# A change to a kernel

A Trainium2 kernel in raw Bass. Each change is traced through the code before it is run; then its result is given, and at the end why.

## The inputs

From the reference program:

~~~python
kernel_name = 'mk_conv_attn_hybrid_d2_conv_nchw512_r4_dbc99f'
~~~

The reference program's inputs, by name, type and shape:

~~~text
x: float32 [16, 128, 28, 28]
L0_conv_dw_w: float32 [128, 1, 3, 3]
L0_conv_dw_b: float32 [128]
L0_conv_bn1_g: float32 [128]
L0_conv_bn1_b: float32 [128]
L0_conv_bn1_m: float32 [128]
L0_conv_bn1_v: float32 [128]
L0_conv_pw_w: float32 [128, 128, 1, 1]
L0_conv_pw_b: float32 [128]
L0_conv_bn2_g: float32 [128]
L0_conv_bn2_b: float32 [128]
L0_conv_bn2_m: float32 [128]
L0_conv_bn2_v: float32 [128]
L1_attn_Wq: float32 [128, 128]
L1_attn_Wk: float32 [128, 128]
L1_attn_Wv: float32 [128, 128]
L1_ffn_Wr: float32 [128, 8]
L1_ffn_W1: float32 [8, 128, 512]
L1_ffn_b1: float32 [8, 512]
L1_ffn_W2: float32 [8, 512, 128]
L1_ffn_b2: float32 [8, 128]
~~~

## The kernel

This version passes the check below. Parts that the changes do not touch are left out, as marked.

~~~python
from contextlib import ExitStack
import concourse.bass as bass
from concourse import mybir
F32 = mybir.dt.float32
F16 = mybir.dt.float16
BF16 = mybir.dt.bfloat16
I32 = mybir.dt.int32
U32 = mybir.dt.uint32
ALU = mybir.AluOpType
ACT = mybir.ActivationFunctionType
AX = mybir.AxisListType
P = 128
IMAGES, SIDE = 16, 28
L = SIDE * SIDE
HALF = L // 2
TOKENS = IMAGES * L
TT, NT = 112, 7
PAD = SIDE + 2
TAPS = 9
EPS = 1e-5
GROUP = 4
DW_THRESH, PW_THRESH = 4.0, 0.001
Q_THRESH, K_THRESH, V_THRESH = 0.25, 0.25, 0.3
E, HID = 8, 512
FC = HID // P
WSCALE = 64.0
TILE = 256
REGION = TOKENS + TILE
TILES = (2 * TOKENS + E * (TILE - 1)) // TILE
LEAST_TILES = 2 * TOKENS // TILE
XROWS = E * REGION + (TILES - LEAST_TILES + 1) * TILE
ROW = 2 * P + 6
SKIP = 1.0e6
MAXT = TOKENS // TILE + 1
BANK = 512
DEEP = 4
LOOP_END = (TILES - 3) // DEEP
POOL_CONSTS = 25
W_LOADS = 18
CHANNEL_PARAMETERS = ("dw_b", "pw_b", "bn1_g", "bn1_b", "bn1_m", "bn1_v", "bn2_g", "bn2_b", "bn2_m", "bn2_v")
GN = 2 * NT
LOGITS = NT * P
NORMS = 2 * NT + 1
STEPS = IMAGES + 4
LOOP_FROM, LOOP_TO = 6, IMAGES - 2
SUM_PARTS = 7
DVE_STEPS = {"x": 4, "norm": 7, "z": 16}
def build(nc, a, out):
    xs = nc.dram_tensor("dispatched_rows", (XROWS, ROW // 2), U32, kind="Internal").ap()
    ys = nc.dram_tensor("expert_rows", (2 * TOKENS, P), F32, kind="Internal").ap()
    x_img = a["x"].rearrange("b c h w -> b c (h w)")
    out_img = out.rearrange("b c h w -> b c (h w)")
    with ExitStack() as ctx:
        def sb(name, shape, dt):
            return ctx.enter_context(nc.sbuf_tensor(name, shape, dt))
        def sem(name):
            return ctx.enter_context(nc.semaphore(name))
        psum = [ctx.enter_context(nc.psum_tensor(f"pair_{n}", [P, 2 * BANK], F32)) for n in "abcd"]
        pa, pb, pc, pd = psum
        ident = sb("ident", [P, P], F32)
        ident16 = sb("ident16", [P, P], F16)
        group_avg = sb("group_avg", [P, P], F32)
        before = sb("before", [P, P], BF16)
# ... lines 64 to 66 left out
        w_t = sb("w_t", [P, 4, P], F32)
        chan = sb("chan", [P, 10], F32)
        dw_w = sb("dw_w", [P, TAPS], F32)
        dw64 = sb("dw64", [P, TAPS], F32)
        tap_diag = sb("tap_diag", [P, 2, TAPS, P], F16)
        bn = sb("bn", [P, 2, 8], F32)
        wr = sb("wr", [P, E], F32)
        wr_c = sb("wr_c", [P, E], F32)
        avg_all = sb("avg_all", [P, P], F32)
        w1 = sb("w1", [P, 2, E * HID], F16)
# ... lines 77 to 84 left out
        xb_x1 = sb("xb_x1", [P, 4 * L], F32)
        xb = xb_x1[:, 0:2 * L].rearrange("p (u l) -> p u l", u=2)
        x1 = xb_x1[:, 2 * L:4 * L].rearrange("p (u l) -> p u l", u=2)
        xn64 = sb("xn64", [P, L], F32)
        padx = sb("padx", [P, 2, 2, PAD, PAD], F16)
        h1 = sb("h1", [P, L], F32)
        h2 = sb("h2", [P, L], F32)
        gs = sb("gs", [P, 32], F32)
        gst = sb("gst", [P, 12], F32)
        pw_masked = sb("pw_masked", [P, P], F32)
        st = sb("st", [TT, 2 * NT * 6], F32)
        ln = sb("ln", [TT, 5, 2 * NT], F32)
        var = sb("var", [P, NORMS], F32)
        root = sb("root", [P, NORMS], F32)
        newt = sb("newt", [P, 2, NORMS], F32)
        rstd = sb("rstd", [P, NORMS], F32)
        shift = sb("shift", [P, NORMS], F32)
# ... lines 102 to 106 left out
        sv = sb("sv", [TT, NT * P], BF16)
# ... lines 108 to 140 left out
        o = w2_place[:, 2 * NT * P:2 * NT * P + 2 * L].rearrange("p (u l) -> p u l", u=2)
        S = {n: sem(n) for n in (
            "w_loaded", "pool_const", "w_turned", "w_copied", "consts_ready", "bn_var", "bn_root",
            "dve_taps", "taps_ready", "dve_set", "b2_split", "b2_moved",
            "x_loaded_0", "x_loaded_1", "again_0", "again_1", "gstat_ready", "gmean_ready", "gvar_ready", "xn_ready", "xhi_ready", "xlo_ready", "conv_ready",
            "h1_ready", "pwm_ready", "pw_ready", "h2_ready", "x1_ready",
            "stats1_ready", "stats2_ready", "var_ready", "root_ready", "norm_ready",
            "t1_ready", "xn1_ready", "xnt_ready", "xt_ready",
            "q_ready", "k_ready", "v_ready", "sq_ready", "sk_ready", "sv_ready",
# ... lines 150 to 160 left out
        PAIRS = IMAGES // 2
        def some(value):
            return not (isinstance(value, int) and value <= 0)
        class Step:
            def __init__(self, k, j, u):
                self.k, self.j, self.u = k, j, u
            def image(self, d):
                if isinstance(self.k, int) and not 0 <= self.k - d < IMAGES:
                    return None
                return self.k - d, self.j + (self.u - d) // 2, (self.u - d) % 2
# ... lines 171 to 178 left out
        def tiles(eng, group):
            group(0, 0, DEEP)
            with eng.Fori(1, LOOP_END) as n:
                group(DEEP * n, n, DEEP)
            for t in range(DEEP * LOOP_END, TILES, DEEP):
                group(t, t // DEEP, min(DEEP, TILES - t))
        def table(engine, entries, t, count, most):
            if isinstance(t, int):
                count = min(count, TILES - t)
            return nc.values_load_multi_w_load_instructions(
                entries[0:1, bass.ds(t, count)], engines=[engine], min_val=0, max_val=most,
                skip_runtime_bounds_check_because="VectorE has bounded every entry of the tables")[1]
        def later(t, n, u, d):
            if isinstance(t, int) and t + d >= TILES:
                return None
            return t + d, n + (u + d) // DEEP, (u + d) % DEEP
# ... lines 195 to 215 left out
            def body(step):
                j = step.j
                if step.u == 0 and step.image(0):
                    if some(2 * j):
                        sp.wait_ge(S["w_lo_ready"], 2 * j)
                    sp.dma_start(w_stage[:, 0, :], a["L1_ffn_W1"][bass.ds(j, 1)].rearrange("a d h -> d (a h)")).then_inc(S["stage_loaded"], 16)
                    sp.dma_start(w_stage[:, 1, :].rearrange("p (f d) -> p f d", f=FC),
                                 a["L1_ffn_W2"][bass.ds(j, 1)].rearrange("a (f p) d -> p (a f) d", p=P)).then_inc(S["stage_loaded"], 16)
                if step.image(3):
                    i, _, u = step.image(3)
                    sp.wait_ge(S["t2_ready"], i + 1)
                    sp.dma_start(t2_all[:, bass.ds(i * L, L)], t2[:, u, :]).then_inc(S[f"t2_kept_{u}"], 16)
                    if not isinstance(i, int) or i + 2 < IMAGES:
                        sp.dma_start(x1[:, u, :], x_img[bass.ds(i + 2, 1)].rearrange("a c l -> c (a l)")).then_inc(S[f"again_{u}"], 16)
                if step.image(0) and (not isinstance(step.k, int) or step.k + 2 < IMAGES):
                    i, _, u = step.image(0)
                    sp.wait_ge(S["xn_ready"], i + 1)
                    sp.dma_start(xb[:, u, :], x_img[bass.ds(i + 2, 1)].rearrange("a c l -> c (a l)")).then_inc(S[f"x_loaded_{u}"], 16)
# ... lines 234 to 260 left out
            def load_y(i, j, u):
                if some(i - 1):
                    sp.wait_ge(S["ysum_ready"], i - 1)
                sp.dma_start(yl[:, u, :, :, :].rearrange("p t k d -> p t (k d)"),
                             y_img[bass.ds(i, 1)].rearrange("a p t d -> p (a t) d")).then_inc(S[f"yl_loaded_{u}"], 16)
# ... lines 266 to 271 left out
        def _(pool):
            G = nc.gpsimd
            done = [0]
            def const(ins):
                done[0] += 1
                ins.then_inc(S["pool_const"], 1)
            def settle():
                pool.wait_ge(S["pool_const"], done[0])
# ... lines 280 to 313 left out
            G.memset(pad_rows[:, :, 2 * P + 2:ROW].bitcast(F32), 0.0).then_inc(S["pad_ready"], 1)
            def gate(name, value):
                pool.wait_ge(S[name], value)
                pool.sem_inc(S["gates"], 1)
            rows_end = pool.to_reg(XROWS - 1)
            table_end = pool.to_reg(2 * TOKENS - 1)
            def body(step):
                if step.image(0):
                    i, _, u = step.image(0)
                    gate("xhi_ready", i + 1)
                    G.tensor_tensor(padx[:, 1, u, 1:1 + SIDE, 1:1 + SIDE], xn64[:, :].rearrange("p (h w) -> p h w", w=SIDE),
                                    padx[:, 0, u, 1:1 + SIDE, 1:1 + SIDE], ALU.subtract).then_inc(S["xlo_ready"], 1)
                if not step.image(4):
                    return
                i, j, u = step.image(4)
                pool.wait_ge(S["hi_ready"], i + 1)
                G.tensor_tensor(rows[:, u, :, P:2 * P], xf[:, :, :], rows[:, u, :, 0:P], ALU.subtract).then_inc(S["lo_ready"], 1)
                gate("lo_ready", i + 1)
                gate("rows_ready", i + 1)
                for t in range(NT):
                    for k in range(2):
                        pool.indirect_dma_start(
                            xs, bass.IndirectOffsetOnAxis(ap=pos[:, u, t, k:k + 1].bitcast(U32), axis=0),
                            rows[:, u, t, :].bitcast(U32), None, bounds_check=rows_end, oob_is_err=False).then_inc(S[f"sent_{u}"], 16)
            steps(pool, body)
            def store_tiles(t0, n, count):
                for u in range(count):
                    gate("y_copied", t0 + u + 1)
                    for s in range(2):
                        pool.indirect_dma_start(
                            ys, bass.IndirectOffsetOnAxis(ap=dest[:, u, s:s + 1].bitcast(U32), axis=0),
                            y[:, u, s, :], None, bounds_check=table_end, oob_is_err=False).then_inc(S[f"stored_{u}"], 16)
            tiles(pool, store_tiles)
        @block.tensor
        def _(pe):
            T = nc.tensor
# ... lines 350 to 353 left out
            last.then_inc(S["w_turned"], 1)
            T.transpose(pb[:, 0:E * FC], b1_raw[:, :], ident[0:E * FC, 0:E * FC]).then_inc(S["w_turned"], 1)
            T.matmul(pc[:, 0:E], avg_all[:], wr[:], start=True, stop=True).then_inc(S["w_turned"], 1)
            pe.wait_ge(S["w_copied"], 3)
            def group_mean(i):
                if some(i - 2):
                    pe.wait_ge(S["sk_ready"], i - 2)
                pe.wait_ge(S["gstat_ready"], i + 1)
                T.matmul(pc[:, 0:2], group_avg[:], gs[:, 8:10], start=True, stop=True).then_inc(S["gmean_ready"], 1)
            def conv(i, u, first, end):
                if first == 0:
                    if some(i):
                        pe.wait_ge(S["h2_ready"], i)
                    pe.wait_ge(S["taps_ready"], 1)
                    pe.wait_ge(S["xhi_ready"], i + 1)
                    pe.wait_ge(S["xlo_ready"], i + 1)
                for p in range(first, end):
                    tap, h = p // 2, p % 2
                    ky, kx = tap // 3, tap % 3
                    for m, (wp, xp) in enumerate(((0, 0), (0, 1), (1, 0))):
                        last = T.matmul(pa[:, h * BANK:h * BANK + HALF], tap_diag[:, wp, tap, :],
                                        padx[:, xp, u, ky + 14 * h:ky + 14 * h + 14, kx:kx + SIDE],
                                        start=(tap == 0 and m == 0), stop=(tap == TAPS - 1 and m == 2))
                if end == 2 * TAPS:
                    last.then_inc(S["conv_ready"], 1)
            def pointwise(i):
                pe.wait_ge(S["pwm_ready"], i + 1)
                pe.wait_ge(S["h1_ready"], i + 1)
                for h in range(2):
                    last = T.matmul(pa[:, h * BANK:h * BANK + HALF], pw_masked[:], h1[:, h * HALF:(h + 1) * HALF], start=True, stop=True)
                last.then_inc(S["pw_ready"], 1)
            def turn_x1(i, u):
                if some(NT * i - 1):
                    pe.wait_ge(S["seen_ready"], NT * i - 1)
                if some(i):
                    pe.wait_ge(S["xt_ready"], i)
                pe.wait_ge(S["x1_ready"], i + 1)
                for t in range(NT):
                    last = T.transpose(pb[0:TT, t * P:(t + 1) * P], x1[:, u, t * TT:(t + 1) * TT], ident[:])
                last.then_inc(S["t1_ready"], 1)
            def turn_xn(i):
                pe.wait_ge(S["xn1_ready"], i + 1)
                for t in range(NT):
                    last = T.transpose(pb[:, t * P:t * P + TT], xn[:, t, :], ident[0:TT, 0:TT])
                last.then_inc(S["xnt_ready"], 1)
            def project(i, w, ready):
                for c0, c1 in ((0, BANK), (BANK, L)):
                    last = T.matmul(pc[:, c0:c1], w_t[:, w, :], xt[:, c0:c1], start=True, stop=True)
                last.then_inc(S[ready], 1)
            def queries(step, i):
                if some(i):
                    pe.wait_ge(S["t2_ready"], i)
                if step.image(0):
                    pe.wait_ge(S["gvar_ready"], i + 3)
                pe.wait_ge(S["xt_ready"], i + 1)
                project(i, 0, "q_ready")
            def keys(i):
                pe.wait_ge(S["sq_ready"], i + 1)
                project(i, 1, "k_ready")
            def values(i):
                for t in range(NT):
                    last = T.matmul(pb[0:TT, t * P:(t + 1) * P], xt[:, t * TT:(t + 1) * TT], w_t[:, 2, :], start=True, stop=True)
                last.then_inc(S["v_ready"], 1)
# ... lines 417 to 466 left out
            def body(step):
                norm, cnv, add, att, moe = (step.image(d) for d in range(5))
                if norm:
                    group_mean(norm[0])
                if att:
                    scores(att[0], (0, 1, 2))
                if cnv:
                    conv(cnv[0], cnv[2], 0, 1)
                if att:
                    scores(att[0], (3,))
                if cnv:
                    conv(cnv[0], cnv[2], 1, 2)
                if att:
                    scores(att[0], (4,))
                if cnv:
                    conv(cnv[0], cnv[2], 2, 3)
                if att:
                    scores(att[0], (5, 6))
                if add:
                    turn_x1(add[0], add[2])
                if moe:
                    turn_t2(moe[0], moe[2])
                if cnv:
                    conv(cnv[0], cnv[2], 3, 6)
                if att:
                    attend(step, att[0])
                if cnv:
                    conv(cnv[0], cnv[2], 6, 14)
                if add:
                    turn_xn(add[0])
                if cnv:
                    conv(cnv[0], cnv[2], 14, 18)
                if add:
                    queries(step, add[0])
                    values(add[0])
                    keys(add[0])
                if cnv:
                    pointwise(cnv[0])
                if moe:
                    rank(moe[0])
            steps(pe, body)
            turned = pa[:].bitcast(F16)
            pe.wait_ge(S["tables_ready"], 1)
            pe.wait_ge(S["b2_moved"], 32)
            pe.wait_ge(S["w_lo_ready"], 2 * E)
            def turn(t, n, u):
# ... lines 513 to 574 left out
        def _(act):
            A = nc.scalar
# ... lines 577 to 579 left out
            act.wait_ge(S["pool_const"], POOL_CONSTS)
            act.wait_ge(S["bn_var"], 1)
            A.activation(bn[:, :, 1], bn[:, :, 0], ACT.Sqrt).then_inc(S["bn_root"], 1)
            def halves(pair):
                return pair[:, :].rearrange("p (h c) -> p h c", h=2)[:, :, 0:HALF]
            act.wait_ge(S["consts_ready"], 1)
            def group_norm(i, u):
                if some(i):
                    act.wait_ge(S["xlo_ready"], i)
                A.activation(xn64[:, :], xb[:, u, :], ACT.Identity, scale=gs[:, 22:23], bias=shift[:, GN:GN + 1]).then_inc(S["xn_ready"], 1)
                if some(i - 1):
                    act.wait_ge(S["conv_ready"], i - 1)
                act.wait_ge(S["xn_ready"], i + 1)
                A.activation(padx[:, 0, u, 1:1 + SIDE, 1:1 + SIDE], xn64[:, :].rearrange("p (h w) -> p h w", w=SIDE),
                             ACT.Identity).then_inc(S["xhi_ready"], 1)
            def first_relu(i):
                if some(i):
                    act.wait_ge(S["pw_ready"], i)
                act.wait_ge(S["conv_ready"], i + 1)
                A.activation(h1[:, :].rearrange("p (h c) -> p h c", h=2), halves(pa), ACT.Relu,
                             scale=bn[:, 0, 2:3], bias=bn[:, 0, 7:8]).then_inc(S["h1_ready"], 1)
            def second_relu(i):
                if some(i):
                    act.wait_ge(S["x1_ready"], i)
                act.wait_ge(S["pw_ready"], i + 1)
                A.activation(h2[:, :].rearrange("p (h c) -> p h c", h=2), halves(pa), ACT.Relu,
                             scale=bn[:, 1, 6:7], bias=bn[:, 1, 7:8]).then_inc(S["h2_ready"], 1)
            def layer_norm(out_, pair, n0, done):
                for t in range(NT):
                    last = A.activation(out_[:, t, :], pair[0:TT, t * P:(t + 1) * P], ACT.Identity,
                                        scale=rstd[0:TT, n0 + t:n0 + t + 1], bias=shift[0:TT, n0 + t:n0 + t + 1])
                last.then_inc(S[done], 1)
            def copy_xt(i):
                if some(i):
                    act.wait_ge(S["v_ready"], i)
                act.wait_ge(S["xnt_ready"], i + 1)
                A.activation(xt[:, :].rearrange("p (t k) -> p t k", k=TT), pb[:, 0:NT * P].rearrange("p (t k) -> p t k", k=P)[:, :, 0:TT],
                             ACT.Copy).then_inc(S["xt_ready"], 1)
            def see(i):
                for t in range(NT):
# ... lines 620 to 622 left out
                    act.wait_ge(S["score_ready"], i * NT + t + 1)
                    A.activation(seen[:, t * L + t * TT:(t + 1) * L], (pd, pb)[t % 2][0:TT, 0:L - t * TT], ACT.Sign).then_inc(S["seen_ready"], 1)
            def high_rows(i, j, u):
                if some(16 * 2 * NT * j):
                    act.wait_ge(S[f"sent_{u}"], 16 * 2 * NT * j)
                act.wait_ge(S["xn2_ready"], i + 1)
                A.activation(rows[:, u, :, 0:P], xf[:, :, :], ACT.Identity).then_inc(S["hi_ready"], 1)
            def high_weights(j):
                act.wait_ge(S["stage_loaded"], 32 * j + 32)
                A.activation(w1[:, 0, bass.ds(j * HID, HID)], w_stage[:, 0, :], ACT.Copy, scale=WSCALE).then_inc(S["w_hi_ready"], 1)
                A.activation(w2[:, 0, bass.ds(j * HID, HID)], w_stage[:, 1, :], ACT.Copy, scale=WSCALE).then_inc(S["w_hi_ready"], 1)
            def deviations(step):
                act.wait_ge(S["var_ready"], step.k + 1)
                A.activation(root[:, :], var[:, :], ACT.Sqrt).then_inc(S["root_ready"], 1)
                act.wait_ge(S["norm_ready"], step.k + 1)
            def body(step):
                norm, cnv, add, att, moe = (step.image(d) for d in range(5))
                if att:
                    see(att[0])
                if norm and step.u == 0:
                    high_weights(step.j)
                deviations(step)
                if add:
                    if some(add[0]):
                        act.wait_ge(S["xnt_ready"], add[0])
                    layer_norm(xn, pb, 0, "xn1_ready")
                if norm:
                    group_norm(norm[0], norm[2])
                if add:
                    copy_xt(add[0])
                if cnv:
                    first_relu(cnv[0])
                if moe:
                    if some(moe[0]):
                        act.wait_ge(S["lo_ready"], moe[0])
                    layer_norm(xf, pd, NT, "xn2_ready")
                    high_rows(*moe)
                if cnv:
                    second_relu(cnv[0])
# ... lines 662 to 664 left out
            def copy_turned(t, n, u):
                if some(FC * (t - 1)):
                    act.wait_ge(S["h_ready"], FC * (t - 1))
                act.wait_ge(S["xrt_ready"], t + 1)
                A.activation(xrt[:, u % 2, :, :].rearrange("p s k -> p (s k)"), turned[:, 2 * BANK * (u % 2):2 * BANK * (u % 2) + 4 * P],
                             ACT.Copy).then_inc(S["xrt_copied"], 1)
# ... lines 671 to 679 left out
            def gate_tanh(t, n, u):
                act.wait_ge(S["arg_ready"], t + 1)
                A.activation(small[:, u, 2, :], small[:, u, 1, :], ACT.Tanh).then_inc(S["tanh_ready"], 1)
# ... lines 683 to 708 left out
        def _(dve):
            V = nc.vector
            class Chain:
                def __init__(self, name, base):
                    self.name, self.base, self.n = name, base, 0
# ... lines 714 to 719 left out
            def bc_last(ap, n):
                return ap.rearrange("p (t k) -> p t k", k=1).broadcast_to([ap.shape[0], ap.shape[1], n])
            def bc_mid(ap, n):
                return ap.rearrange("p (k e) -> p k e", k=1).broadcast_to([ap.shape[0], n, ap.shape[1]])
            def newton(link, v, r, t0, t1, out_):
                link(V.reciprocal(out_, r))
                link(V.scalar_tensor_tensor(out=t0, in0=out_, scalar=-0.5, in1=out_, op0=ALU.mult, op1=ALU.mult))
                link(V.tensor_tensor(t1, t0, v, ALU.mult))
                link(V.scalar_tensor_tensor(out=out_, in0=t1, scalar=1.5, in1=out_, op0=ALU.add, op1=ALU.mult))
# ... lines 729 to 731 left out
            chan_bn = chan[:, 2:10].rearrange("p (l k) -> p l k", l=2)
            V.tensor_scalar(bn[:, :, 0], chan_bn[:, :, 3], EPS, None, ALU.add).then_inc(S["bn_var"], 1)
            dve.wait_ge(S["bn_root"], 1)
            dve.wait_ge(S["bn_var"], 1)
# ... lines 736 to 740 left out
            dve.wait_ge(S["w_turned"], 3)
            V.tensor_copy(w_t[:, :, :].rearrange("p n c -> p (n c)"), pa[:, 0:4 * P]).then_inc(S["w_copied"], 1)
            V.tensor_copy(b1[:, :], pb[:, 0:E * FC]).then_inc(S["w_copied"], 1)
            V.tensor_tensor(wr_c[:, :], wr[:, :], pc[:, 0:E], ALU.subtract).then_inc(S["w_copied"], 1)
            V.tensor_scalar(bn[:, 0, 2:3], bn[:, 0, 6:7], 1.0 / (WSCALE * WSCALE), None, ALU.mult).then_inc(S["consts_ready"], 1)
            def make_taps():
                link = Chain("dve_taps", 0)
                link(V.tensor_scalar(dw64[:, :], dw_w[:, :], WSCALE, None, ALU.mult))
                for tap in range(TAPS):
                    last = V.tensor_scalar(tap_diag[:, 0, tap, :], ident[:], dw64[:, tap:tap + 1], None, ALU.mult)
                link(last)
                for tap in range(TAPS):
                    last = V.scalar_tensor_tensor(out=tap_diag[:, 1, tap, :], in0=ident[:], scalar=dw64[:, tap:tap + 1],
                                                  in1=tap_diag[:, 0, tap, :], op0=ALU.mult, op1=ALU.subtract)
                last.then_inc(S["taps_ready"], 1)
            def group_sums(part, image):
                if not image:
                    return
                i, j, u = image
                stats = gst[:, :].rearrange("p (q k) -> p k q", k=3)
                if part == 0:
                    dve.wait_ge(S[f"x_loaded_{u}"], 16 * j + 16)
                    V.bn_stats(gst[:, 0:6], xb[:, u, 0:HALF])
                elif part == 1:
                    V.bn_stats(gst[:, 6:12], xb[:, u, HALF:L]).then_inc(S["dve_w"], 1)
                elif part == 2:
                    dve.wait_ge(S["dve_w"], 3 * i + 1)
                    V.tensor_tensor(gs[:, 0:4], stats[:, 1], stats[:, 1], ALU.mult).then_inc(S["dve_w"], 1)
                elif part == 3:
                    V.tensor_reduce(gs[:, 8:9], stats[:, 1], AX.X, ALU.add)
                elif part == 4:
                    dve.wait_ge(S["dve_w"], 3 * i + 2)
                    V.tensor_reduce(gs[:, 4:5], gs[:, 0:4], AX.X, ALU.add)
                elif part == 5:
                    V.tensor_reduce(gs[:, 5:6], stats[:, 2], AX.X, ALU.add).then_inc(S["dve_w"], 1)
                elif part == 6:
                    dve.wait_ge(S["dve_w"], 3 * i + 3)
                    V.scalar_tensor_tensor(out=gs[:, 9:10], in0=gs[:, 4:5], scalar=float(L // 4), in1=gs[:, 5:6],
                                           op0=ALU.mult, op1=ALU.add).then_inc(S["gstat_ready"], 1)
            def group_variance(i):
                dve.wait_ge(S["gmean_ready"], i + 1)
                V.tensor_scalar(gs[:, 14:15], pc[:, 0:1], 0.25, None, ALU.mult)
                V.tensor_scalar(gs[:, 15:16], pc[:, 1:2], 1.0 / L, EPS, ALU.mult, ALU.add)
                V.tensor_scalar(gs[:, 16:17], pc[:, 0:1], -0.25, None, ALU.mult).then_inc(S["gvar_ready"], 1)
                dve.wait_ge(S["gvar_ready"], i + 1)
                V.scalar_tensor_tensor(out=var[:, GN:GN + 1], in0=gs[:, 14:15], scalar=gs[:, 16:17], in1=gs[:, 15:16], op0=ALU.mult, op1=ALU.add)
            def token_stats(pair, n0, done):
                for t in range(NT):
                    last = V.bn_stats(st[:, 6 * (n0 + t):6 * (n0 + t) + 6], pair[0:TT, t * P:(t + 1) * P])
                last.then_inc(S[done], 1)
            def variances(link, step):
# ... lines 792 to 800 left out
                link(V.scalar_tensor_tensor(out=ln[:, 4, :], in0=ln[:, 3, :], scalar=P / 4.0, in1=ln[:, 2, :], op0=ALU.mult, op1=ALU.add))
                V.tensor_scalar(var[0:TT, 0:GN], ln[:, 4, :], 1.0 / P, EPS, ALU.mult, ALU.add).then_inc(S["var_ready"], 1)
            def scales(link, step):
                dve.wait_ge(S["root_ready"], step.k + 1)
                dve.wait_ge(S["var_ready"], step.k + 1)
                newton(link, var[:, :], root[:, :], newt[:, 0, :], newt[:, 1, :], rstd[:, :])
                if step.image(0):
                    V.tensor_scalar(gs[:, 22:23], rstd[:, GN:GN + 1], WSCALE, None, ALU.mult)
                    V.scalar_tensor_tensor(out=shift[:, GN:GN + 1], in0=gs[:, 16:17], scalar=WSCALE, in1=rstd[:, GN:GN + 1],
                                           op0=ALU.mult, op1=ALU.mult)
                V.scalar_tensor_tensor(out=shift[0:TT, 0:GN], in0=ln[:, 0, :], scalar=-0.5, in1=rstd[0:TT, 0:GN],
                                       op0=ALU.mult, op1=ALU.mult).then_inc(S["norm_ready"], 1)
            def mask_weights(i):
                link = Chain("dve_x", DVE_STEPS["x"] * i)
                dve.wait_ge(S["h1_ready"], i + 1)
                if some(i):
                    dve.wait_ge(S["pw_ready"], i)
                link(V.tensor_reduce(gs[:, 24:25], h1[:, :], AX.X, ALU.max))
                link(V.tensor_scalar(gs[:, 25:26], gs[:, 24:25], DW_THRESH, None, ALU.is_ge))
                V.tensor_scalar(pw_masked[:], w_t[:, 3, :], gs[:, 25:26], None, ALU.mult).then_inc(S["pwm_ready"], 1)
            def add_block(i, j, u):
                link = Chain("dve_x", DVE_STEPS["x"] * i + 2)
                dve.wait_ge(S["h2_ready"], i + 1)
                link(V.tensor_reduce(gs[:, 26:27], h2[:, :], AX.X, ALU.max))
                link(V.tensor_scalar(gs[:, 27:28], gs[:, 26:27], PW_THRESH, None, ALU.is_ge))
                assert link.n + 2 == DVE_STEPS["x"], link.n
                dve.wait_ge(S[f"again_{u}"], 16 * j + 16)
                V.scalar_tensor_tensor(out=x1[:, u, :], in0=h2[:, :], scalar=gs[:, 27:28], in1=x1[:, u, :],
                                       op0=ALU.mult, op1=ALU.add).then_inc(S["x1_ready"], 1)
            def spikes(out_, in_, i, threshold, ready, done):
                dve.wait_ge(S[ready], i + 1)
                V.tensor_scalar(out_, in_, threshold, None, ALU.is_ge).then_inc(S[done], 1)
            def hide_later(i):
                if some(NT * i + NT):
                    dve.wait_ge(S["seen_ready"], NT * i + NT)
                diag = seen.rearrange("p (t k) -> p t k", k=L + TT)[:, :, 0:TT]
                V.tensor_tensor(diag, diag, bc_mid(causal[0:TT, :], NT), ALU.mult).then_inc(S["tri_ready"], 1)
            def add_attention(i, j, u):
                if some(16 * j):
                    dve.wait_ge(S[f"t2_kept_{u}"], 16 * j)
                dve.wait_ge(S["att_ready"], i + 1)
                dve.wait_ge(S["x1_ready"], i + 1)
                V.tensor_tensor(t2[:, u, :].rearrange("p (h c) -> p h c", h=2), pc[:, :].rearrange("p (h c) -> p h c", h=2)[:, :, 0:HALF],
                                x1[:, u, :].rearrange("p (h c) -> p h c", h=2), ALU.add).then_inc(S["t2_ready"], 1)
            def rt3(k):
                return rt[:, k, :].rearrange("p (t e) -> p t e", e=E)
            def pick(link, values, best, out_mask, parts, image):
                link(V.tensor_reduce(rs[:, best, :], rt3(values), AX.X, ALU.max), parts[0], image)
                link(V.tensor_tensor(rt3(1), rt3(values), bc_last(rs[:, best, :], E), ALU.is_equal), parts[1], image)
                link(V.tensor_tensor(rt3(2), rt3(1), bc_mid(descend[0:TT, :], NT), ALU.mult), parts[2], image)
                link(V.tensor_reduce(rs[:, 3, :], rt3(2), AX.X, ALU.max), parts[3], image)
                link(V.tensor_tensor(rt3(out_mask), rt3(2), bc_last(rs[:, 3, :], E), ALU.is_equal), parts[4], image)
            def take_logits(i):
                V.tensor_copy(rt[:, 10, :], pd[0:TT, LOGITS:LOGITS + NT * E]).then_inc(S["logit_read"], 1)
            def route(i, j, u, following):
                link = Chain("dve_z", DVE_STEPS["z"] * i)
                dve.wait_ge(S["logit_read"], i + 1)
                dve.wait_ge(S["norm_ready"], i + 5)
                link(V.tensor_tensor(rt3(0), rt3(10), bc_last(rstd[0:TT, NT:2 * NT], E), ALU.mult), 0, following)
                pick(link, 0, 0, 4, (1, 2, 3, 4, 5), following)
                link(V.scalar_tensor_tensor(out=rt[:, 5, :], in0=rt[:, 4, :], scalar=-3.0e38, in1=rt[:, 0, :], op0=ALU.mult, op1=ALU.add), 6, following)
                pick(link, 5, 2, 6, (None,) * 5, None)
                V.tensor_tensor(chosen[:, 0:NT * E], rt[:, 4, :], rt[:, 6, :], ALU.add).then_inc(S["chosen_ready"], 1)
                if some(16 * 2 * NT * j):
                    dve.wait_ge(S[f"sent_{u}"], 16 * 2 * NT * j)
                fields = rows[:, u, :, 2 * P:ROW].bitcast(F32)
                V.tensor_scalar(fields[:, :, 0], token[:, :], 2.0, None, ALU.mult)
                V.tensor_scalar(fields[:, :, 1], rs[:, 3, :], -1.0, float(E), ALU.mult, ALU.add)
                V.tensor_tensor(fields[:, :, 2], rs[:, 2, :], rs[:, 0, :], ALU.subtract)
                link(V.tensor_scalar(token[:, :], token[:, :], float(L), None, ALU.add))
                return link
            def place(link, i, u):
                dve.wait_ge(S["rank_ready"], i + 1)
                link(V.tensor_tensor(rt3(7), pd[0:TT, 0:NT * E].rearrange("p (t e) -> p t e", e=E), bc_mid(base[0:TT, :], NT), ALU.add))
                V.tensor_tensor(base[:, :], base[:, :], pd[:, NT * E:(NT + 1) * E], ALU.add).then_inc(S["rank_read"], 1)
                dve.wait_ge(S["rank_read"], i + 1)
                V.tensor_tensor(rt3(8), rt3(4), rt3(7), ALU.mult)
                link(V.tensor_tensor(rt3(9), rt3(6), rt3(7), ALU.mult))
                V.tensor_reduce(rs[:, 10, :], rt3(8), AX.X, ALU.add)
                link(V.tensor_reduce(rs[:, 11, :], rt3(9), AX.X, ALU.add))
                V.tensor_copy(pos[:, u, :, :].rearrange("p t k -> p k t"), rs[:, 10:12, :]).then_inc(S["rows_ready"], 1)
                assert link.n == DVE_STEPS["z"], link.n
            def low_weights(j):
                dve.wait_ge(S["w_hi_ready"], 2 * j + 2)
                for w, stage in ((w1, 0), (w2, 1)):
                    V.scalar_tensor_tensor(out=w[:, 1, bass.ds(j * HID, HID)], in0=w_stage[:, stage, :], scalar=WSCALE,
                                           in1=w[:, 0, bass.ds(j * HID, HID)], op0=ALU.mult, op1=ALU.subtract).then_inc(S["w_lo_ready"], 1)
            def body(step):
                norm, cnv, add, att, moe = (step.image(d) for d in range(5))
                following = step.image(-1) if not isinstance(step.k, int) or step.k + 1 < IMAGES else None
                norm_link = Chain("dve_norm", DVE_STEPS["norm"] * step.k)
                if norm:
                    group_variance(norm[0])
                if att:
                    hide_later(att[0])
                if add:
                    dve.wait_ge(S["t1_ready"], add[0] + 1)
                    token_stats(pb, 0, "stats1_ready")
                if moe:
                    dve.wait_ge(S["t2t_ready"], moe[0] + 1)
                    token_stats(pd, NT, "stats2_ready")
                    take_logits(moe[0])
                variances(norm_link, step)
                scales(norm_link, step)
                if att:
                    add_attention(*att)
                if norm and step.u == 1:
                    low_weights(step.j)
                if isinstance(step.k, int) and step.k == 0:
                    make_taps()
                if moe:
                    z_link = route(*moe, following)
                else:
                    for part in range(SUM_PARTS):
                        group_sums(part, following)
                if add:
                    spikes(sq[:, :], pc[:, 0:L], add[0], Q_THRESH, "q_ready", "sq_ready")
                if cnv:
                    mask_weights(cnv[0])
                if add:
                    spikes(sv[:, :], pb[0:TT, 0:NT * P], add[0], V_THRESH, "v_ready", "sv_ready")
                    spikes(sk[:, :], pc[:, 0:L], add[0], K_THRESH, "k_ready", "sk_ready")
                if moe:
                    place(z_link, moe[0], moe[2])
                if cnv:
                    add_block(*cnv)
                assert norm_link.n == DVE_STEPS["norm"], norm_link.n
# ... lines 928 to 972 left out
            def gv(u, h):
                return g[:, u % 2, 2 * h:2 * h + 2, :].rearrange("p f k -> p (f k)")
            def gate(t, n, u):
                dve.wait_ge(S["tanh_ready"], t + 1)
                V.tensor_scalar(small[:, u, 3, :], small[:, u, 2, :], 0.5 / WSCALE, 0.5 / WSCALE, ALU.mult, ALU.add).then_inc(S["gate_ready"], 1)
            def gated(t, n, u):
                dve.wait_ge(S["y_ready"], t + 1)
                dve.wait_ge(S["gate_ready"], t + 1)
                b0 = (u % 2) * BANK
                V.tensor_tensor(y[:, u, :, :], pd[:, b0:b0 + 2 * P].rearrange("p (s c) -> p s c", s=2),
                                bc_last(small[:, u, 3, :], P), ALU.mult).then_inc(S["y_copied"], 1)
# ... lines 984 to 999 left out
            def sum_rows(i, j, u):
                if some(i - 1):
                    dve.wait_ge(S["yt_ready"], i - 1)
                dve.wait_ge(S[f"yl_loaded_{u}"], 16 * j + 16)
                V.tensor_tensor(ysum[:, u, :, :], yl[:, u, :, 0, :], yl[:, u, :, 1, :], ALU.add).then_inc(S["ysum_ready"], 1)
            def add_rows(i, j, u):
                dve.wait_ge(S["yt_ready"], i + 1)
                if some(16 * j):
                    dve.wait_ge(S[f"out_{u}"], 16 * j)
                V.tensor_tensor(o[:, u, :].rearrange("p (t k) -> p t k", k=TT), (pa, pb)[u][:, 0:NT * P].rearrange("p (t k) -> p t k", k=P)[:, :, 0:TT],
                                t2_all[:, bass.ds(i * L, L)].rearrange("p (t k) -> p t k", k=TT), ALU.add).then_inc(S["o_ready"], 1)
# ... lines 1011 to 1021 left out
_INS = ["x"] + ["L0_conv_" + n for n in ("dw_w", "dw_b", "bn1_g", "bn1_b", "bn1_m", "bn1_v", "pw_w", "pw_b", "bn2_g", "bn2_b", "bn2_m", "bn2_v")] \
    + ["L1_attn_" + n for n in ("Wq", "Wk", "Wv")] + ["L1_ffn_" + n for n in ("Wr", "W1", "b1", "W2", "b2")]
def kernel(**inputs):
# ... lines 1025 to 1030 left out
    for name in _INS:
        v = _np.ascontiguousarray(inputs[name])
        arrays[f"in_{name}"] = v
        args[name] = nc.dram_tensor(f"in_{name}", v.shape, _mybir.dt.from_np(v.dtype), kind="ExternalInput").ap()
    shape = tuple(inputs["x"].shape)
    out = nc.dram_tensor("out_0", shape, _mybir.dt.float32, kind="ExternalOutput").ap()
# ... lines 1037 to 1040 left out
~~~

## The check

Each version is built for the chip and then run in the instruction-level simulator with its race detector on. The run must end, and the outputs must be finite and agree with the reference within bounds. A version can fail by a data race, a semaphore race, a deadlock, NaN or inf, wrong values, a read of memory that it has not written, or a refusal by the build. The simulator fills memory that was never written with NaN and refuses most reads of bytes that still belong to an earlier tile. The race detector takes semaphore waits and drains, with what follows from them, as order. Queue order serves between TensorE's matmuls and transposes, except in the row-tile case below; on another engine it does not order a compute instruction's write after an earlier compute instruction's read, whatever the distance. It also counts as data races, when nothing orders them, two engines on one PSUM bank and 32-partition quadrant, reads included; two matmuls from different row tiles of one tiling mode into one bank and quadrant; and two Pool instructions in which different Q7 cores both read or both write the same 16 partitions, the cores being counted from each operand's start partition. A wait on an engine's compute instruction covers its earlier compute instructions. Most reads of SBUF or PSUM bytes last written under another tensor's name are refused, padding included.

## Change 1, to the kernel above

~~~diff
--- before.py
+++ after.py
@@ -17,6 +17,10 @@
 TT, NT = 112, 7
 PAD = SIDE + 2
 TAPS = 9
+Q = 4
+QL = L // Q
+QROWS = SIDE // Q
+B = P // Q
 EPS = 1e-5
 GROUP = 4
 DW_THRESH, PW_THRESH = 4.0, 0.001
@@ -57,6 +61,9 @@
             return ctx.enter_context(nc.semaphore(name))
         psum = [ctx.enter_context(nc.psum_tensor(f"pair_{n}", [P, 2 * BANK], F32)) for n in "abcd"]
         pa, pb, pc, pd = psum
+        quarters = pa[:, :].rearrange("p (b s c) -> p b s c", b=2, s=2)[:, :, :, 0:QL]
+        def quarter_at(n):
+            return n % 2 * BANK + n // 2 * (BANK // 2)
         ident = sb("ident", [P, P], F32)
         ident16 = sb("ident16", [P, P], F16)
         group_avg = sb("group_avg", [P, P], F32)
@@ -67,9 +74,14 @@
         w_t = sb("w_t", [P, 4, P], F32)
         chan = sb("chan", [P, 10], F32)
         dw_w = sb("dw_w", [P, TAPS], F32)
-        dw64 = sb("dw64", [P, TAPS], F32)
-        tap_diag = sb("tap_diag", [P, 2, TAPS, P], F16)
+        fold = sb("fold", [P, B], F32)
+        same = sb("same", [P, Q, B], F32)
+        own = sb("own", [P, Q], F32)
+        tap_diag = sb("tap_diag", [P, TAPS, B], F32)
         bn = sb("bn", [P, 2, 8], F32)
+        bn_own = sb("bn_own", [P, 2, Q], F32)
+        bn_q = sb("bn_q", [P, 2, Q], F32)
+        pw_q = sb("pw_q", [P, Q, P], F32)
         wr = sb("wr", [P, E], F32)
         wr_c = sb("wr_c", [P, E], F32)
         avg_all = sb("avg_all", [P, P], F32)
@@ -85,13 +97,13 @@
         xb_x1 = sb("xb_x1", [P, 4 * L], F32)
         xb = xb_x1[:, 0:2 * L].rearrange("p (u l) -> p u l", u=2)
         x1 = xb_x1[:, 2 * L:4 * L].rearrange("p (u l) -> p u l", u=2)
-        xn64 = sb("xn64", [P, L], F32)
-        padx = sb("padx", [P, 2, 2, PAD, PAD], F16)
-        h1 = sb("h1", [P, L], F32)
+        padx = sb("padx", [P, 2, PAD, PAD], F32)
+        h1 = sb("h1", [P, Q, QL], F32)
         h2 = sb("h2", [P, L], F32)
         gs = sb("gs", [P, 32], F32)
+        live = sb("live", [P, 3, Q], F32)
         gst = sb("gst", [P, 12], F32)
-        pw_masked = sb("pw_masked", [P, P], F32)
+        pw_masked = sb("pw_masked", [P, Q, P], F32)
         st = sb("st", [TT, 2 * NT * 6], F32)
         ln = sb("ln", [TT, 5, 2 * NT], F32)
         var = sb("var", [P, NORMS], F32)
@@ -141,9 +153,9 @@
         o = w2_place[:, 2 * NT * P:2 * NT * P + 2 * L].rearrange("p (u l) -> p u l", u=2)
         S = {n: sem(n) for n in (
             "w_loaded", "pool_const", "w_turned", "w_copied", "consts_ready", "bn_var", "bn_root",
-            "dve_taps", "taps_ready", "dve_set", "b2_split", "b2_moved",
-            "x_loaded_0", "x_loaded_1", "again_0", "again_1", "gstat_ready", "gmean_ready", "gvar_ready", "xn_ready", "xhi_ready", "xlo_ready", "conv_ready",
-            "h1_ready", "pwm_ready", "pw_ready", "h2_ready", "x1_ready",
+            "fold_ready", "same_ready", "own_ready", "pw_spread", "taps_ready", "dve_set", "pe_gates", "b2_split", "b2_moved",
+            "x_loaded_0", "x_loaded_1", "again_0", "again_1", "gstat_ready", "gmean_ready", "gvar_ready", "xn_ready", "conv_ready",
+            "h1_ready", "live_ready", "live_folded", "pwm_ready", "pw_ready", "h2_ready", "x1_ready",
             "stats1_ready", "stats2_ready", "var_ready", "root_ready", "norm_ready",
             "t1_ready", "xn1_ready", "xnt_ready", "xt_ready",
             "q_ready", "k_ready", "v_ready", "sq_ready", "sk_ready", "sv_ready",
@@ -318,11 +330,6 @@
             rows_end = pool.to_reg(XROWS - 1)
             table_end = pool.to_reg(2 * TOKENS - 1)
             def body(step):
-                if step.image(0):
-                    i, _, u = step.image(0)
-                    gate("xhi_ready", i + 1)
-                    G.tensor_tensor(padx[:, 1, u, 1:1 + SIDE, 1:1 + SIDE], xn64[:, :].rearrange("p (h w) -> p h w", w=SIDE),
-                                    padx[:, 0, u, 1:1 + SIDE, 1:1 + SIDE], ALU.subtract).then_inc(S["xlo_ready"], 1)
                 if not step.image(4):
                     return
                 i, j, u = step.image(4)
@@ -355,6 +362,16 @@
             T.transpose(pb[:, 0:E * FC], b1_raw[:, :], ident[0:E * FC, 0:E * FC]).then_inc(S["w_turned"], 1)
             T.matmul(pc[:, 0:E], avg_all[:], wr[:], start=True, stop=True).then_inc(S["w_turned"], 1)
             pe.wait_ge(S["w_copied"], 3)
+            pe.wait_ge(S["own_ready"], 1)
+            for n in range(Q):
+                T.matmul(psum[n][:, 0:P], same[n * B:(n + 1) * B, :, :].rearrange("p q b -> p (q b)"), w_t[n * B:(n + 1) * B, 3, :],
+                         start=True, stop=True, tile_position=(n * B, 0))
+            T.matmul(pa[:, BANK:BANK + 2 * Q], same[:, :, :].rearrange("p q b -> p (q b)"), bn_own[:, :, :].rearrange("p l q -> p (l q)"),
+                     start=True, stop=True).then_inc(S["pw_spread"], 1)
+            pe.wait_ge(S["w_copied"], 5)
+            def gate(name, value):
+                pe.wait_ge(S[name], value)
+                pe.sem_inc(S["pe_gates"], 1)
             def group_mean(i):
                 if some(i - 2):
                     pe.wait_ge(S["sk_ready"], i - 2)
@@ -363,24 +380,29 @@
             def conv(i, u, first, end):
                 if first == 0:
                     if some(i):
-                        pe.wait_ge(S["h2_ready"], i)
-                    pe.wait_ge(S["taps_ready"], 1)
-                    pe.wait_ge(S["xhi_ready"], i + 1)
-                    pe.wait_ge(S["xlo_ready"], i + 1)
-                for p in range(first, end):
-                    tap, h = p // 2, p % 2
+                        gate("h2_ready", i)
+                    gate("taps_ready", 1)
+                    gate("xn_ready", i + 1)
+                for n in range(first, end):
+                    half, tap = n // TAPS, n % TAPS
                     ky, kx = tap // 3, tap % 3
-                    for m, (wp, xp) in enumerate(((0, 0), (0, 1), (1, 0))):
-                        last = T.matmul(pa[:, h * BANK:h * BANK + HALF], tap_diag[:, wp, tap, :],
-                                        padx[:, xp, u, ky + 14 * h:ky + 14 * h + 14, kx:kx + SIDE],
-                                        start=(tap == 0 and m == 0), stop=(tap == TAPS - 1 and m == 2))
+                    for c in (2 * half, 2 * half + 1):
+                        for q in range(Q):
+                            last = T.matmul(pa[q * B:(q + 1) * B, quarter_at(c):quarter_at(c) + QL], tap_diag[c * B:(c + 1) * B, tap, :],
+                                            padx[c * B:(c + 1) * B, u, ky + QROWS * q:ky + QROWS * q + QROWS, kx:kx + SIDE],
+                                            start=(tap == 0), stop=(tap == TAPS - 1), tile_position=(c * B, q * B))
                 if end == 2 * TAPS:
                     last.then_inc(S["conv_ready"], 1)
+            def fold_live(i):
+                pe.wait_ge(S["live_ready"], i + 1)
+                T.matmul(pa[:, QL:QL + Q], same[:, :, :].rearrange("p q b -> p (q b)"), live[:, 1, :], start=True, stop=True).then_inc(S["live_folded"], 1)
             def pointwise(i):
-                pe.wait_ge(S["pwm_ready"], i + 1)
-                pe.wait_ge(S["h1_ready"], i + 1)
-                for h in range(2):
-                    last = T.matmul(pa[:, h * BANK:h * BANK + HALF], pw_masked[:], h1[:, h * HALF:(h + 1) * HALF], start=True, stop=True)
+                gate("pwm_ready", i + 1)
+                for half in range(2):
+                    for c in range(Q):
+                        for q in (2 * half, 2 * half + 1):
+                            last = T.matmul(pa[:, quarter_at(q):quarter_at(q) + QL], pw_masked[q * B:(q + 1) * B, c, :], h1[q * B:(q + 1) * B, c, :],
+                                            start=(c == 0), stop=(c == Q - 1), tile_position=(q * B, 0))
                 last.then_inc(S["pw_ready"], 1)
             def turn_x1(i, u):
                 if some(NT * i - 1):
@@ -499,6 +521,9 @@
                 if add:
                     queries(step, add[0])
                     values(add[0])
+                if cnv:
+                    fold_live(cnv[0])
+                if add:
                     keys(add[0])
                 if cnv:
                     pointwise(cnv[0])
@@ -580,29 +605,24 @@
             act.wait_ge(S["pool_const"], POOL_CONSTS)
             act.wait_ge(S["bn_var"], 1)
             A.activation(bn[:, :, 1], bn[:, :, 0], ACT.Sqrt).then_inc(S["bn_root"], 1)
-            def halves(pair):
-                return pair[:, :].rearrange("p (h c) -> p h c", h=2)[:, :, 0:HALF]
             act.wait_ge(S["consts_ready"], 1)
             def group_norm(i, u):
-                if some(i):
-                    act.wait_ge(S["xlo_ready"], i)
-                A.activation(xn64[:, :], xb[:, u, :], ACT.Identity, scale=gs[:, 22:23], bias=shift[:, GN:GN + 1]).then_inc(S["xn_ready"], 1)
                 if some(i - 1):
                     act.wait_ge(S["conv_ready"], i - 1)
-                act.wait_ge(S["xn_ready"], i + 1)
-                A.activation(padx[:, 0, u, 1:1 + SIDE, 1:1 + SIDE], xn64[:, :].rearrange("p (h w) -> p h w", w=SIDE),
-                             ACT.Identity).then_inc(S["xhi_ready"], 1)
+                A.activation(padx[:, u, 1:1 + SIDE, 1:1 + SIDE], xb[:, u, :].rearrange("p (h w) -> p h w", w=SIDE),
+                             ACT.Identity, scale=rstd[:, GN:GN + 1], bias=shift[:, GN:GN + 1]).then_inc(S["xn_ready"], 1)
             def first_relu(i):
                 if some(i):
                     act.wait_ge(S["pw_ready"], i)
                 act.wait_ge(S["conv_ready"], i + 1)
-                A.activation(h1[:, :].rearrange("p (h c) -> p h c", h=2), halves(pa), ACT.Relu,
-                             scale=bn[:, 0, 2:3], bias=bn[:, 0, 7:8]).then_inc(S["h1_ready"], 1)
+                for c in range(Q):
+                    last = A.activation(h1[:, c, :], pa[:, quarter_at(c):quarter_at(c) + QL], ACT.Relu, scale=bn_q[:, 0, c:c + 1], bias=bn_q[:, 1, c:c + 1])
+                last.then_inc(S["h1_ready"], 1)
             def second_relu(i):
                 if some(i):
                     act.wait_ge(S["x1_ready"], i)
                 act.wait_ge(S["pw_ready"], i + 1)
-                A.activation(h2[:, :].rearrange("p (h c) -> p h c", h=2), halves(pa), ACT.Relu,
+                A.activation(h2[:, :].rearrange("p (s b c) -> p b s c", s=2, b=2), quarters, ACT.Relu,
                              scale=bn[:, 1, 6:7], bias=bn[:, 1, 7:8]).then_inc(S["h2_ready"], 1)
             def layer_norm(out_, pair, n0, done):
                 for t in range(NT):
@@ -742,17 +762,20 @@
             V.tensor_copy(w_t[:, :, :].rearrange("p n c -> p (n c)"), pa[:, 0:4 * P]).then_inc(S["w_copied"], 1)
             V.tensor_copy(b1[:, :], pb[:, 0:E * FC]).then_inc(S["w_copied"], 1)
             V.tensor_tensor(wr_c[:, :], wr[:, :], pc[:, 0:E], ALU.subtract).then_inc(S["w_copied"], 1)
-            V.tensor_scalar(bn[:, 0, 2:3], bn[:, 0, 6:7], 1.0 / (WSCALE * WSCALE), None, ALU.mult).then_inc(S["consts_ready"], 1)
-            def make_taps():
-                link = Chain("dve_taps", 0)
-                link(V.tensor_scalar(dw64[:, :], dw_w[:, :], WSCALE, None, ALU.mult))
-                for tap in range(TAPS):
-                    last = V.tensor_scalar(tap_diag[:, 0, tap, :], ident[:], dw64[:, tap:tap + 1], None, ALU.mult)
-                link(last)
-                for tap in range(TAPS):
-                    last = V.scalar_tensor_tensor(out=tap_diag[:, 1, tap, :], in0=ident[:], scalar=dw64[:, tap:tap + 1],
-                                                  in1=tap_diag[:, 0, tap, :], op0=ALU.mult, op1=ALU.subtract)
-                last.then_inc(S["taps_ready"], 1)
+            V.tensor_reduce(fold[:, :], ident[:].rearrange("p (q b) -> p b q", q=Q), AX.X, ALU.add).then_inc(S["fold_ready"], 1)
+            V.tensor_reduce(own[:, :], ident[:].rearrange("p (q b) -> p q b", q=Q), AX.X, ALU.add).then_inc(S["fold_ready"], 1)
+            dve.wait_ge(S["fold_ready"], 2)
+            V.tensor_copy(same[:, :, :], bc_mid(fold[:, :], Q)).then_inc(S["same_ready"], 1)
+            V.tensor_tensor(bn_own[:, 0, :], own[:, :], bn[:, 0, 6:7].broadcast_to([P, Q]), ALU.mult)
+            dve.wait_ge(S["same_ready"], 1)
+            V.tensor_tensor(bn_own[:, 1, :], own[:, :], bn[:, 0, 7:8].broadcast_to([P, Q]), ALU.mult).then_inc(S["own_ready"], 1)
+            V.tensor_tensor(tap_diag[:, :, :], bc_mid(fold[:, :], TAPS), bc_last(dw_w[:, :], B), ALU.mult).then_inc(S["taps_ready"], 1)
+            dve.wait_ge(S["pw_spread"], 1)
+            for n in range(Q):
+                V.tensor_copy(pw_q[:, n, :], psum[n][:, 0:P])
+            V.tensor_copy(bn_q[:, :, :].rearrange("p l q -> p (l q)"), pa[:, BANK:BANK + 2 * Q]).then_inc(S["w_copied"], 2)
+            dve.wait_ge(S["w_copied"], 5)
+            dve.sem_inc(S["consts_ready"], 1)
             def group_sums(part, image):
                 if not image:
                     return
@@ -805,19 +828,21 @@
                 dve.wait_ge(S["var_ready"], step.k + 1)
                 newton(link, var[:, :], root[:, :], newt[:, 0, :], newt[:, 1, :], rstd[:, :])
                 if step.image(0):
-                    V.tensor_scalar(gs[:, 22:23], rstd[:, GN:GN + 1], WSCALE, None, ALU.mult)
-                    V.scalar_tensor_tensor(out=shift[:, GN:GN + 1], in0=gs[:, 16:17], scalar=WSCALE, in1=rstd[:, GN:GN + 1],
-                                           op0=ALU.mult, op1=ALU.mult)
+                    V.tensor_tensor(shift[:, GN:GN + 1], gs[:, 16:17], rstd[:, GN:GN + 1], ALU.mult)
                 V.scalar_tensor_tensor(out=shift[0:TT, 0:GN], in0=ln[:, 0, :], scalar=-0.5, in1=rstd[0:TT, 0:GN],
                                        op0=ALU.mult, op1=ALU.mult).then_inc(S["norm_ready"], 1)
-            def mask_weights(i):
+            def find_live(i):
                 link = Chain("dve_x", DVE_STEPS["x"] * i)
                 dve.wait_ge(S["h1_ready"], i + 1)
+                link(V.tensor_reduce(live[:, 0, :], h1[:, :, :], AX.X, ALU.max))
+                V.tensor_scalar(live[:, 1, :], live[:, 0, :], DW_THRESH, None, ALU.is_ge).then_inc(S["live_ready"], 1)
+            def mask_weights(i):
+                link = Chain("dve_x", DVE_STEPS["x"] * i + 1)
+                dve.wait_ge(S["live_folded"], i + 1)
                 if some(i):
                     dve.wait_ge(S["pw_ready"], i)
-                link(V.tensor_reduce(gs[:, 24:25], h1[:, :], AX.X, ALU.max))
-                link(V.tensor_scalar(gs[:, 25:26], gs[:, 24:25], DW_THRESH, None, ALU.is_ge))
-                V.tensor_scalar(pw_masked[:], w_t[:, 3, :], gs[:, 25:26], None, ALU.mult).then_inc(S["pwm_ready"], 1)
+                link(V.tensor_scalar(live[:, 2, :], pa[:, QL:QL + Q], 0.5, None, ALU.is_ge))
+                V.tensor_tensor(pw_masked[:, :, :], pw_q[:, :, :], bc_last(live[:, 2, :], P), ALU.mult).then_inc(S["pwm_ready"], 1)
             def add_block(i, j, u):
                 link = Chain("dve_x", DVE_STEPS["x"] * i + 2)
                 dve.wait_ge(S["h2_ready"], i + 1)
@@ -906,8 +931,6 @@
                     add_attention(*att)
                 if norm and step.u == 1:
                     low_weights(step.j)
-                if isinstance(step.k, int) and step.k == 0:
-                    make_taps()
                 if moe:
                     z_link = route(*moe, following)
                 else:
@@ -916,9 +939,12 @@
                 if add:
                     spikes(sq[:, :], pc[:, 0:L], add[0], Q_THRESH, "q_ready", "sq_ready")
                 if cnv:
+                    find_live(cnv[0])
+                if add:
+                    spikes(sv[:, :], pb[0:TT, 0:NT * P], add[0], V_THRESH, "v_ready", "sv_ready")
+                if cnv:
                     mask_weights(cnv[0])
                 if add:
-                    spikes(sv[:, :], pb[0:TT, 0:NT * P], add[0], V_THRESH, "v_ready", "sv_ready")
                     spikes(sk[:, :], pc[:, 0:L], add[0], K_THRESH, "k_ready", "sk_ready")
                 if moe:
                     place(z_link, moe[0], moe[2])
~~~

### Trace

1. The diff, hunk by hunk.
 - Constants: `Q`=4, `QL`=196, `QROWS`=7, `B`=32.
 - `quarters` and `quarter_at(n)` view `pa`: starts 0, 512, 256, 768 for n=0..3.
 - SBUF: `dw64` and `xn64` go. `tap_diag`, `padx`, `h1` and `pw_masked` are reshaped. `fold`, `same`, `own`, `bn_own`, `bn_q`, `pw_q` and `live` come.
 - Semaphores: `dve_taps`, `xhi_ready` and `xlo_ready` go. `fold_ready`, `same_ready`, `own_ready`, `pw_spread`, `pe_gates`, `live_ready` and `live_folded` come.
 - Pool: the `xlo_ready` subtraction goes.
 - PE: setup spreads `w_t` and `bn_own` through `same`; `conv` becomes 32x32 tiles; `fold_live` is new; `pointwise` becomes 32-row tiles.
 - ACT: one-pass `group_norm`; four-part `first_relu`; `second_relu` reads `quarters`.
 - DVE: new setup; `scales` loses WSCALE; `find_live` and `mask_weights` split; body order changes.

2. SBUF space. `padx` stays at 7200 bytes per partition (2·2·900·2 before, 2·900·4 now). `xn64` gives back 3136 and `tap_diag` shrinks from 4608 to 1152. `pw_q` adds 2048 and `pw_masked` 1536. The net is a decrease, so space is no concern.

3. Setup values. `fold[p,b]` sums identity over q, giving 1 where p%32==b. `same[p,q,b]` repeats it, and `own[p,q]` is 1 where p//32==q. Spread matmul n contracts rows 32n..32n+31, so `psum[n][m,o]` = `w_t[32n+m%32,3,o]`. `bn_q[m,l,q]` becomes the BN value of channel 32q+m%32. Both are what the later scale, bias and mask need.

4. Setup order. Are the operands complete? PE waits `w_copied` 3 and `own_ready` 1; the latter is on a DVE instruction after `same` and both halves of `bn_own`. The old PSUM reads of `pa`, `pb` and `pc` are covered by `w_copied` 3. The four row tiles write four different tensors. The full-array matmul goes to bank 1 of `pa`, away from `psum[0]`'s bank 0. `pw_spread` releases the DVE copies, whose last one adds 2, giving 5. PE and `consts_ready` both follow 5. The Trainium skill gives 1 as the compute increment; no printed line shows a refusal of 2, so a small doubt remains. The DVE reads of `fold` follow `fold_ready` 2.

5. Padding. The zeroing of `padx` borders is in lines left out. The tensor keeps its name; the verdict cannot rest there.

6. `group_norm`. Image 0 reads `rstd[:,14:15]` and `shift[:,14:15]` after `norm_ready` 1. Can step 1's `newton` overwrite `rstd` early? It waits `root_ready` 2, whose Sqrt follows `group_norm(0)` in ACT's strict FIFO, and a wait on that instruction covers earlier ones. For image 2, slot u=0 of `padx` waits `conv_ready` 1, so image 0's conv is done. SP reloads `xb` after `xn_ready`, now raised by the instruction that reads `xb`. Closed at image 15 in the same way.

7. Conv arithmetic. n runs 0..17, half=n//9. At n=0, c=0 and 1, for q=0..3: output `pa[32q.., quarter_at(c)]`, weights on rows 32c, pixels from row 7q. Channel 32c+b, quarter q lands on partition 32q+b, which `h1[32q+b,c,:]` and `bn_q[:,l,c]` match. The factor 1/WSCALE² has gone together with both scalings.

8. Accumulation bits. `start` clears one bank across the quadrant written. Within half 0, c=0 owns bank 0 and c=1 bank 1; half 1's c=2 starts in bank 0 only after c=0 has issued tap 8. In queue order, no open group is cleared.

9. Row tiles within a half. Does any pair share bank and quadrant? c=0 is row tile 0 in bank 0, c=1 is row tile 32 in bank 1. They differ in bank, so each half alone is clean.

10. The half boundary. The body calls `conv(..., 6, 14)`, which holds n=8 and n=9 together. At n=8 c=0,q=0 writes `pa[0:32, 0:196]`, bank 0 quadrant 0, from row tile 0. Then at n=9 c=2,q=0 writes `pa[0:32, 256:452]`, the same bank and quadrant, from row tile 64, with seven matmuls between. Is there a wait? `gate` calls stand only under `if first == 0`, and `then_inc` only at `end == 18`. The loop contains no semaphore or drain. The columns are disjoint, but the hazard is by bank and quadrant: the Trainium skill's PSUM page says different row tiles may not access one bank at the same time and that software must synchronise them. The tiling mode is 32x32 for both. The matmuls between only touch other quadrants or bank 1 and order nothing across row tiles. This pair is unordered; so is c=1 against c=3 in bank 1.

11. Could FIFO completion of matmuls close it? The TensorE page reports matmuls finishing in program order, yet it also shows tiles running concurrently, starts about 4 ns apart, so seven matmuls leave overlap possible at 196 columns each. The check excludes different row tiles of one tiling mode in one bank and quadrant from queue order. It stays open.

12. `pointwise`. Half 0 ends with c=3, q=0 then q=1 (row tiles 0, 32; banks 0, 1). Half 1 begins c=0, q=2: row tile 64 into `pa[:, 256:452]`, bank 0, all quadrants. The `gate("pwm_ready")` stands before both halves only. This is the same kind of unordered pair.

13. `fold_live`. It writes `pa[:,196:200]`, in a gap of bank 0. `live_ready` follows `h1_ready`, so ACT's reads are done. DVE reads the gap after `live_folded`, and pointwise starts after `pwm_ready`. `live[:,1]` for image i+1 is rewritten only after `mask_weights(i)` waited `live_folded`; slots 0 and 2 are covered by `pw_ready`, which follows `pwm_ready`. Chain counts are 1+1+2=4, equal to `DVE_STEPS["x"]`.

14. Deadlock. PE runs queries, values, fold_live, keys, pointwise; DVE runs sq, find_live, sv, mask, sk. `fold_live` needs find_live, which needs sq and `h1`; mask needs `live_folded`, issued by then; keys needs sq only. No cycle is seen.

15. `second_relu`: `quarters` index (b,s) is quarter 2s+b, and `h2` as "(s b c)" agrees. Three free dimensions are used.

16. Weighing. Values and cross-engine waits trace well. The half boundary in `conv` occurs for the very first image on every schedule, with no semaphore between two row tiles on one bank and quadrant, and `pointwise` repeats it. The forecast is a data race of the PSUM-bank kind, first in conv at n=8 to n=9. The residual doubts are how the detector bounds concurrency on TensorE and the increment of 2.

Verdict before the run: it fails with a data race (chance of passing: 20 in 100).

### Result

The version failed with a data race.

~~~text
PsumBankConflict: PSUM bank conflict (core 0): PE WRITE(pair_a) and the earlier PE WRITE(pair_a) both use PSUM bank 0, partitions 0-31, and nothing orders them: the earlier instruction is PE instruction #78 and engine PE is only synchronized with PE instructions through #12. PSUM collision: two Tensor Engine matmuls from different row tiles (stationary operands at SBUF partitions 0 and 64, tiling mode 32x32) write the same PSUM bank quadrant (partitions 0-31 and 0-31) without ordering. The PE array runs different row tiles of one tiling mode concurrently; on trn2 this is NRT error 1004 (PSUM_COLLISION) at 4 or more fp32 columns per matmul and silently wrong sums at 1-2 columns.
Prior Instruction I-844 :  PE Matmult out=[dt.float32@pair_a_set:[[1024, 32], [1, 196]]] in=[dt.float32@padx_set+62:[[1800, 32], [30, 7], [1, 28]], dt.float32@tap_diag_set+256:[[288, 32], [1, 32]]] start_tensor_calc=False stop_tensor_calc=True tile_size=(32, 32) tile_position=(0, 0) 
Current Instruction I-852 :  PE Matmult out=[dt.float32@pair_a_set+256:[[1024, 32], [1, 196]]] in=[dt.float32@padx_set+115200:[[1800, 32], [30, 7], [1, 28]], dt.float32@tap_diag_set+18432:[[288, 32], [1, 32]]] start_tensor_calc=True stop_tensor_calc=False tile_size=(32, 32) tile_position=(64, 0) 
~~~

## Trying a fix

Step 10 found this fault: #78 (I-844, `pair_a_set`, tile_position (0, 0)) closes tap 8 of c=0, and I-852 (`pair_a_set+256`, (64, 0)) opens c=2 with no wait between. Step 12's `pointwise` boundary needs the same completion wait, since `pa` has only two banks for four row tiles.

~~~diff
--- before.py
+++ after.py
@@ -154,5 +154,5 @@
         S = {n: sem(n) for n in (
             "w_loaded", "pool_const", "w_turned", "w_copied", "consts_ready", "bn_var", "bn_root",
-            "fold_ready", "same_ready", "own_ready", "pw_spread", "taps_ready", "dve_set", "pe_gates", "b2_split", "b2_moved",
+            "fold_ready", "same_ready", "own_ready", "pw_spread", "taps_ready", "dve_set", "pe_gates", "half_done", "b2_split", "b2_moved",
             "x_loaded_0", "x_loaded_1", "again_0", "again_1", "gstat_ready", "gmean_ready", "gvar_ready", "xn_ready", "conv_ready",
             "h1_ready", "live_ready", "live_folded", "pwm_ready", "pw_ready", "h2_ready", "x1_ready",
@@ -386,4 +386,6 @@
                 for n in range(first, end):
                     half, tap = n // TAPS, n % TAPS
+                    if n == TAPS:
+                        gate("half_done", 2 * i + 1)
                     ky, kx = tap // 3, tap % 3
                     for c in (2 * half, 2 * half + 1):
@@ -392,4 +394,6 @@
                                             padx[c * B:(c + 1) * B, u, ky + QROWS * q:ky + QROWS * q + QROWS, kx:kx + SIDE],
                                             start=(tap == 0), stop=(tap == TAPS - 1), tile_position=(c * B, q * B))
+                    if n == TAPS - 1:
+                        last.then_inc(S["half_done"], 1)
                 if end == 2 * TAPS:
                     last.then_inc(S["conv_ready"], 1)
@@ -400,8 +404,12 @@
                 gate("pwm_ready", i + 1)
                 for half in range(2):
+                    if half == 1:
+                        gate("half_done", 2 * i + 2)
                     for c in range(Q):
                         for q in (2 * half, 2 * half + 1):
                             last = T.matmul(pa[:, quarter_at(q):quarter_at(q) + QL], pw_masked[q * B:(q + 1) * B, c, :], h1[q * B:(q + 1) * B, c, :],
                                             start=(c == 0), stop=(c == Q - 1), tile_position=(q * B, 0))
+                    if half == 0:
+                        last.then_inc(S["half_done"], 1)
                 last.then_inc(S["pw_ready"], 1)
             def turn_x1(i, u):
~~~

`half_done` rises on the last matmul of each first half, and a wait on it covers the earlier ones. Per image it rises once in `conv` and once in `pointwise`, so 2i+1 and 2i+2 match, and each later increment follows the previous wait on PE. The increments precede their waits, so no deadlock comes. Setup, the fp32 arithmetic and left-out lines have not yet been exercised to the end, and could still hide a second fault. Chance of passing: 80 in 100.

The patched version passed the check.

The run confirms the patched version in the simulator; it was not run on a chip. The patch cures the fault: `half_done` is a completion increment on a matmul, and PE waits for it before another row tile enters the bank and quadrant. It gives up the overlap of the two halves at each boundary. The `pointwise` hunk was not tested alone, and the message named only the `conv` pair.

## Why change 1 failed

The deciding rule is in the check's text, the message and the Trainium skill's PSUM page: row tiles of one tiling mode may not write one bank and quadrant unsynchronised. The kernel before the change used full 128-row matmuls in `conv` and `pointwise`, so it had no different row tiles there. A chip would likely be harmed too: that page measured error 1004 at 4 or more fp32 columns per matmul, and here there are 196; not run on a chip.

The trace in hindsight. The forecast of a data race was right, and step 10 decided it. Step 11 held the pair unordered in spite of queue order; the message confirms that the check does not count queue order across different row tiles of one tiling mode in one bank and quadrant. Step 12's pair in `pointwise` was never reported, and the patched version orders it as well. The patched version keeps `then_inc(S["w_copied"], 2)`, so the increment of 2 doubted in step 4 is accepted in the simulator. Step 5 left the `padx` borders to left-out lines, and the pass settles that for the simulator.

To carry over. When full-array matmuls are split into row tiles, list for each PSUM bank and quadrant which row tiles of one tiling mode write it, at loop-half boundaries too, and look for a completion wait between two different ones: disjoint columns and queue order do not separate them.
